# A change to a kernel

A Trainium2 kernel in raw Bass. Each change is traced through the code before it is run; then its result is given, and at the end why.

## The inputs

The reference program's inputs, by name, type and shape:

~~~text
x: float32 [32, 128, 128]
cond_256: float32 [32, 32]
L0_cond_Wq: float32 [128, 128]
L0_cond_Wk: float32 [128, 128]
L0_cond_Wv: float32 [128, 128]
L0_cond_Wo: float32 [128, 128]
L0_cond_g1w: float32 [128, 32]
L0_cond_g1b: float32 [128]
L0_cond_b1w: float32 [128, 32]
L0_cond_b1b: float32 [128]
L0_cond_g2w: float32 [128, 32]
L0_cond_g2b: float32 [128]
L0_cond_b2w: float32 [128, 32]
L0_cond_b2b: float32 [128]
L0_cond_gate_w: float32 [512, 128]
L0_cond_hid_w: float32 [512, 128]
L0_cond_out_w: float32 [128, 512]
~~~

## The kernel

This version passes the check below. Parts that the changes do not touch are left out, as marked.

~~~python
from contextlib import ExitStack
import concourse.bass as bass
from concourse import mybir
ALU = mybir.AluOpType
ACT = mybir.ActivationFunctionType
AX = mybir.AxisListType
F32 = mybir.dt.float32
F32R = mybir.dt.float32r
BF16 = mybir.dt.bfloat16
EPS = 1e-6
def bass_cond_transformer_block(
    nc: bass.Bass,
# ... lines 13 to 20 left out
):
    L, B, D = x.shape
    DT = cond.shape[0]
    H = 16
    DH = D // H
    HC = ffn_out_w.shape[1]
    NB = 4
    G = B // NB
    W = NB * L
    HALVES = 2
    HH = H // HALVES
    HQ = 4
    BEATS = 2 * NB
    BW = HALVES * HQ * L
    WIN = 2
    PB = NB // WIN
    PW = PB * L
    PIECES = WIN * HC
# ... lines 39 to 67 stand in the diff
            return ctx.enter_context(nc.sbuf_tensor(name, shape, dt))
        def bank(name, width=512):
            return ctx.enter_context(nc.psum_tensor(name, [128, width], F32))
        def sem(name):
            return ctx.enter_context(nc.semaphore(name))
# ... lines 73 to 76 left out
        ffn_in_s = sb("ffn_in_s", [D, 2, HC * 128])
        ffn_out_s = sb("ffn_out_s", [128, HC, D])
        qk_hi = sb("qk_hi", [D, 2, D], F32R)
        qk_lo = sb("qk_lo", [D, 2, D], F32R)
        ffn_hi = sb("ffn_hi", [D, 2, HC * 128], F32R)
        ffn_lo = sb("ffn_lo", [D, 2, HC * 128], F32R)
        mod = sb("mod", [D, 4, B])
# ... lines 84 to 90 stand in the diff
        ms1 = sb("ms1", [L, NB])
        inv1 = sb("inv1", [L, NB])
        xs1 = sb("xs1", [L, 2, NB, D])
# ... lines 94 to 108 stand in the diff
        o_s = sb("o_s", [L, D])
# ... lines 110 to 121 left out
        resid = sb("resid", [L, 2, NB, D])
# ... lines 123 to 130 stand in the diff
        s_modw, s_modb, s_attnw = sem("s_modw"), sem("s_modb"), sem("s_attnw")
        s_ffnin, s_ffnout = sem("s_ffnin"), sem("s_ffnout")
        s_stack = [sem(f"s_stack{u}") for u in range(NBUF)]
        s_shiftrow = [[sem(f"s_shiftrow{u}{b}") for b in range(NB)] for u in range(NBUF)]
        s_out = sem("s_out")
        s_ident0, s_ident, s_mhalf, s_nmax0, s_ones, s_table = (sem("s_ident0"), sem("s_ident"), sem("s_mhalf"),
                                                                sem("s_nmax0"), sem("s_ones"), sem("s_table"))
        s_zero = sem("s_zero")
        s_va0 = [sem(f"s_va0{u}") for u in range(VBUF)]
        s_onerows = [sem(f"s_onerows{u}") for u in range(NBUF)]
        s_zeroq, s_zerok = [sem(f"s_zeroq{u}") for u in range(NBUF)], [sem(f"s_zerok{u}") for u in range(NBUF)]
        s_modp, s_mod, s_whi, s_wlo = sem("s_modp"), sem("s_mod"), sem("s_whi"), sem("s_wlo")
        s_sq1 = sem("s_sq1")
# ... lines 144 to 152 stand in the diff
        s_ms2, s_inv2, s_xs2, s_xt2, s_xn2, s_hi2, s_lo2 = (sem("s_ms2"), sem("s_inv2"), sem("s_xs2"), sem("s_xt2"),
                                                            sem("s_xn2"), sem("s_hi2"), sem("s_lo2"))
        s_up, s_tanh, s_gated, s_h, s_y, s_resid, s_fin = (sem("s_up"), sem("s_tanh"), sem("s_gated"), sem("s_h"),
                                                           sem("s_y"), sem("s_resid"), sem("s_fin"))
        def buf(g):
            return g % NBUF
# ... lines 159 to 169 stand in the diff
            return slice((e * HQ + j) * L, (e * HQ + j + 1) * L)
        def due(T, first, n=1, every=1, since=0, floor=None):
            out = []
            for g in range(since, G):
                for i in range(n):
                    at = BEATS * g + first + every * i
# ... lines 176 to 203 stand in the diff
        @block.sync
        def _(sp):
            def stack_rows(g, dst, parts, part_of, part, ready):
# ... lines 207 to 246 stand in the diff
            sp.dma_start(x_s[:, W:2 * W], x_cols[:, W:2 * W]).then_inc(s_x[1], 16)
            sp.dma_start(attn_w_s[:], attn_w).then_inc(s_attnw, 16)
# ... lines 249 to 257 stand in the diff
                for g, half in due(T, MAXT, 2, HQ):
                    shift_rows(g, half)
                for g, _ in due(T, STACK, since=2):
                    stack(g)
            sp.wait_ge(s_out, 16 * WIN * G)
        @block.tensor
        def _(pe):
            def split_product(dst, w_hi, w_lo, v_hi, v_lo):
                pe.matmul(dst, w_hi, v_hi, start=True, stop=False)
                pe.matmul(dst, w_hi, v_lo, start=False, stop=False)
                return pe.matmul(dst, w_lo, v_hi, start=False, stop=True)
            def a_transpose(g, b, T=None):
                pe.wait_ge(s_xs1, g + 1)
                if T is not None:
                    if scores_in(T) is not None:
# ... lines 273 to 291 stand in the diff
                mm.then_inc(s_v, 1)
# ... lines 293 to 302 stand in the diff
                    half = slice(2 * n * L, 2 * (n + 1) * L)
                    pe.wait_ge(s_lo1, n + 1)
                    mm = split_product(key_dst(0)[:, half], qk_hi[:, 1, :], qk_lo[:, 1, :], xn1_hi[:, half],
                                       xn1_lo[:, half])
# ... lines 307 to 368 stand in the diff
                        mm = pe.matmul(pv[VW * j:VW * j + VW, (t % 2) * L:(t % 2 + 1) * L],
                                       va[vbuf(g)][:, t // 2, at:at + VW], p_s[:, (BEATS * g + t) % PBUF, pair_cols(e, j)],
                                       start=(e == 0), stop=(e == HALVES - 1))
                mm.then_inc(s_pv, 1)
            def c_tr2(g, i):
# ... lines 374 to 379 stand in the diff
            def c_tro(g, i):
                pe.wait_ge(s_o, NB * g + i + 1)
                pe.transpose(tok[:, 2 * L:3 * L], o_s[:], ident[:]).then_inc(s_oTp, 1)
# ... lines 383 to 392 left out
            def d_gate_up(g, p):
                w, ch = divmod(p, HC)
                if g == 0 and p == 0:
                    pe.wait_ge(s_wlo, 2)
                if ch == 0:
                    pe.wait_ge(s_lo2, NB * g + PB * (w + 1))
                n = PIECES * g + p
# ... lines 400 to 406 stand in the diff
                hi, lo = (x[:, PB * w:PB * (w + 1), :].rearrange("d b l -> d (b l)") for x in (xn2_hi, xn2_lo))
                split_product(ffn_dst(n)[:, 0:PW], ffn_hi[:, 0, cs], ffn_lo[:, 0, cs], hi, lo)
                split_product(ffn_dst(n)[:, PW:2 * PW], ffn_hi[:, 1, cs], ffn_lo[:, 1, cs], hi, lo).then_inc(s_up, 1)
            def d_out(g, w, half):
# ... lines 411 to 418 stand in the diff
                        pe.wait_ge(s_fin, WIN * g + w)
                pe.wait_ge(s_h, PIECES * g + HC * w + 2 * half + 2)
                for ch in (2 * half, 2 * half + 1):
# ... lines 422 to 432 left out
            for b in range(NB):
                a_transpose(0, b)
            first_key()
# ... lines 436 to 474 stand in the diff
                    for g, half in due(T, OUT + WSTEP * w, 2):
                        d_out(g, w, half)
                for g, i in due(T, WO, NB, 2):
                    c_wo(g, i)
# ... lines 479 to 486 stand in the diff
                    a_key(g)
                for g, _ in due(T, QUERY, since=2):
                    a_query(g)
        @block.scalar
        def _(act):
# ... lines 492 to 497 left out
            def a_norm(g, b):
                act.wait_ge(s_xt1, NB * g + b + 1)
                if b == 0 and g >= 3:
                    act.wait_ge(s_v, g - 2)
                    act.wait_ge(s_lo1, 2 * (g - 2))
                act.activation(xn1[:, g % 3, b, :], xt1_dst(g, b), ACT.Identity,
                               scale=mod[:, 0, bass.ds(g * NB + b, 1)],
                               bias=mod[:, 1, bass.ds(g * NB + b, 1)]).then_inc(s_xn1, 1)
            def a_values(g):
                act.wait_ge(s_v, g + 1)
                if g < VBUF:
                    act.wait_ge(s_va0[g], 3)
                else:
                    act.wait_ge(s_pv, BEATS * (g - VBUF + 1))
                heads = va[vbuf(g)][:].rearrange("l b (e q) -> l (b e) q", e=HALVES)[:, :, 0:HH * VW]
                act.activation(heads.rearrange("l n (h v) -> l n h v", v=VW)[:, :, :, 0:DH],
                               proj[:].rearrange("l (n h d) -> l n h d", h=HH, d=DH), ACT.Copy).then_inc(s_va, 1)
            def a_high(g, ready, src, dst, done):
# ... lines 516 to 525 stand in the diff
                if n >= PBUF:
                    act.wait_ge(s_pv, n - PBUF + 1)
                act.activation(p_s[:, n % PBUF, :], score[:], ACT.Exp, scale=SCALE).then_inc(s_exp, 1)
# ... lines 529 to 553 left out
            def zero_fill(dst, done):
                act.activation(dst, zero[:].to_broadcast([128, dst.shape[1]]), ACT.Copy).then_inc(done, 1)
            def stack_high_queries():
                act.wait_ge(s_qhi, 1)
# ... lines 558 to 571 stand in the diff
                act.activation(mod[:, i, :], tok[:, i * B:(i + 1) * B], ACT.Identity,
                               bias=mod_b_s[:, i:i + 1]).then_inc(s_mod, 1)
            act.wait_ge(s_mod, 4)
# ... lines 575 to 597 stand in the diff
                for g, _ in due(T, QUERY + 1, since=2):
                    a_high(g, s_q, query_dst(g), qp, s_qhi)
                for g, t in due(T, 0, BEATS):
# ... lines 601 to 608 stand in the diff
                    d_tanh(g, p)
                for g, _ in due(T, MEAN, since=4):
                    a_mean(g)
                for g, i in due(T, XT2, NB, 2):
# ... lines 613 to 622 stand in the diff
        def _(dve):
# ... lines 624 to 630 left out
            def a_hi(g, n):
                dve.wait_ge(s_xn1, NB * g + 2 * n + 2)
                if n == 0 and g > 0:
                    dve.wait_ge(s_q, g)
# ... lines 635 to 648 stand in the diff
                                  inv1[:].unsqueeze(2).to_broadcast([L, NB, D]), ALU.mult).then_inc(s_xs1, 1)
            def lo_first(n):
                dve.wait_ge(s_hi1, n + 1)
                at = slice(2 * n * L, 2 * (n + 1) * L)
                dve.tensor_tensor(xn1_lo[:, at], xn1[:, 0, 2 * n:2 * n + 2, :].rearrange("d b l -> d (b l)"),
                                  xn1_hi[:, at].bitcast(F32), ALU.subtract).then_inc(s_lo1, 1)
            def b_max(g, t):
                dve.wait_ge(s_raw, BEATS * g + t + 1)
                if t == 0:
# ... lines 658 to 678 stand in the diff
                heads = tok[:, 0:2 * L].rearrange("l (q v) -> l q v", v=VW)
                dve.reciprocal(rden[:].rearrange("l (q e) -> l q e", e=HALVES),
                               heads[:, :, DEN:DEN + HALVES]).then_inc(s_rden, 1)
# ... lines 682 to 719 left out
            def d_final(g, w):
                dve.wait_ge(s_y, 2 * WIN * g + 2 * w + 2)
                dve.wait_ge(s_resid, WIN * g + w + 1)
                dve.tensor_tensor(x_s[:, window_cols(g, w)], out_dst(g, w)[:, 0:PB * D],
                                  resid[:, g % 2, PB * w:PB * (w + 1), :].rearrange("l b d -> l (b d)"),
# ... lines 725 to 732 stand in the diff
            scale_first(0)
            a_mean(1)
            dve.wait_ge(s_attnw, 16)
            dve.tensor_copy(qk_hi[:], attn_w_s[:, 0:2, :]).then_inc(s_whi, 1)
            for n in range(2):
# ... lines 738 to 758 stand in the diff
                for g, w in due(T, FINAL, WIN, WSTEP):
                    d_final(g, w)
                for g, i in due(T, X1, NB, 2):
                    c_x1(g, i)
# ... lines 763 to 782 stand in the diff
        def _(pool):
# ... lines 784 to 796 left out
            def a_lo(g, n):
                pool.wait_ge(s_hi1, 2 * g + n + 1)
                if n == 0 and g > 0:
                    pool.wait_ge(s_q, g)
# ... lines 801 to 812 stand in the diff
                if n > 0:
# ... lines 814 to 834 left out
            def zero_keys(u):
# ... lines 836 to 841 stand in the diff
                    heads = va[u][:, :, e * HH * VW:(e + 1) * HH * VW].rearrange("l b (h v) -> l b h v", v=VW)
                    pool.memset(heads[:, :, :, DEN + e:DEN + e + 1], 1.0).then_inc(s_va0[u], 1)
            pool.memset(mhalf[:], -0.5).then_inc(s_mhalf, 1)
            pool.memset(ident[:], 0.0).then_inc(s_ident0, 1)
# ... lines 846 to 854 left out
            a_inv(0)
# ... lines 856 to 876 stand in the diff
                    d_scale(g, i)
                for g, i in due(T, HI2, NB, 2):
# ... lines 879 to 889 stand in the diff
                    a_inv(g)
                for g, _ in due(T, SCALE1, since=4):
                    a_scale(g)
def kernel(x, cond_256, L0_cond_Wq, L0_cond_Wk, L0_cond_Wv, L0_cond_Wo, L0_cond_g1w, L0_cond_g1b, L0_cond_b1w,
           L0_cond_b1b, L0_cond_g2w, L0_cond_g2b, L0_cond_b2w, L0_cond_b2b, L0_cond_gate_w, L0_cond_hid_w,
           L0_cond_out_w):
    import numpy as np
    import concourse.bacc as bacc
    from concourse.bass_utils import run_bass_kernel_spmd
# ... lines 899 to 906 stand in the diff
    arrays = {
        "x": x.transpose(1, 0, 2),
# ... lines 909 to 915 stand in the diff
    arrays = {f"in_{n}": np.ascontiguousarray(a) for n, a in arrays.items()}
    nc = bacc.Bacc("TRN2", target_bir_lowering=False, num_devices=1)
    aps = [nc.dram_tensor(n, a.shape, mybir.dt.from_np(a.dtype), kind="ExternalInput").ap() for n, a in arrays.items()]
    batch, length, _ = x.shape
# ... lines 920 to 923 left out
~~~

## The check

Each version is built for the chip and then run in the instruction-level simulator with its race detector on. The run must end, and the outputs must be finite and agree with the reference within bounds. A version can fail by a data race, a semaphore race, a deadlock, NaN or inf, wrong values, a read of memory that it has not written, or a refusal by the build. The simulator fills memory that was never written with NaN and refuses most reads of bytes that still belong to an earlier tile.

## Change 1, to the kernel above

~~~diff
--- before.py
+++ after.py
@@ -39,29 +39,32 @@
     VW = 32
     VROW = HH * VW + DH
     DEN = HALVES * DH
-    PARTS = 3
-    Q_PART = [0, 0, 0, 1, 1, 2]
-    K_PART = [0, 1, 2, 0, 1, 0]
+    PARTS = 2
+    TILES = 4
+    TROWS = 32
+    STRIDE = 4
+    Q_PART = [0, 0, 1]
+    K_PART = [0, 1, 0]
     NBUF = 3
     VBUF = 2
     PBUF = 3
     MB = NB // 2
     MROWS = H * MB
-    HALF_ROWS = 64
-    RAW_ROWS = 62
+    RAW_ROWS = TROWS - 1
     SHIFT = RAW_ROWS
     STK = 16 * 2 * len(Q_PART)
     SCALE = float(DH) ** -0.5
     assert D == 128 and L == 128 and W == 512 and B % (2 * NB) == 0 and H * DH == D and HC == 4
     MEAN, INV1, SCALE1, XT1, HI1 = -30, -28, -26, -23, -15
-    VALUE, KEY, QUERY = -2, -14, -13
+    VALUE, KEY, QUERY = -7, -14, -13
     STACK = -12
-    RAW, MAXT = -7, -3
+    RAW, MAXT = -5, -2
+    APART = 3
     PV = 1
     OT, TR2, NORM, TRO, WO, X1, INV2, XT2, HI2, RESID = 2, 2, 2, 3, 3, 4, 5, 6, 7, 6
     FFN, OUT, FINAL, WSTEP = 10, 15, 17, HC + 1
     LAST = BEATS * (G - 1) + FINAL + WSTEP
-    SPREAD = BEATS * G + RAW + 1 - FFN
+    SPREAD = BEATS * G + MAXT + 1 - FFN
     ctx = ExitStack()
     with ctx:
         def sb(name, shape, dt=F32):
@@ -84,7 +87,7 @@
         ident = sb("ident", [128, 128])
         mhalf = sb("mhalf", [128, NB])
         zero = sb("zero", [128, 1])
-        ones = sb("ones", [H * NB, L], BF16)
+        ones = sb("ones", [H * NB, L])
         x_s = sb("x_s", [L, B * D])
         sqx = sb("sqx", [L, NB, D])
         sq1 = sb("sq1", [L, NB])
@@ -94,15 +97,14 @@
         xn1 = sb("xn1", [D, 3, NB, L])
         xn1_hi = sb("xn1_hi", [D, W], F32R)
         xn1_lo = sb("xn1_lo", [D, W], F32R)
-        qp = sb("qp", [D, 2, PARTS, W], BF16)
-        kp = sb("kp", [D, 2, PARTS, W], BF16)
-        q_rest = sb("q_rest", [D, W])
-        k_rest = sb("k_rest", [D, W])
-        qs = [sb(f"qs{u}", [128, HH, W], BF16) for u in range(NBUF)]
-        ks = [sb(f"ks{u}", [128, HH, W], BF16) for u in range(NBUF)]
+        qp = sb("qp", [D, 2, PARTS, W], F32R)
+        kp = sb("kp", [D, 2, PARTS, W], F32R)
+        qs = [sb(f"qs{u}", [128, HQ, W], F32R) for u in range(NBUF)]
+        ks = [sb(f"ks{u}", [128, HQ, W], F32R) for u in range(NBUF)]
         va = [sb(f"va{u}", [L, NB, HALVES * VROW]) for u in range(VBUF)]
         nmax = [sb(f"nmax{u}", [L, 2 * 128]) for u in range(2)]
-        shift = sb("shift", [MROWS, 2, 2, L], BF16)
+        shift = sb("shift", [MROWS, 2, L], F32R)
+        shift_first = sb("shift_first", [H, MB, L], F32R)
         p_s = sb("p_s", [L, PBUF, BW])
         ot_s = sb("ot_s", [128, 2, 2 * L])
         rden = sb("rden", [L, H])
@@ -123,8 +125,8 @@
         score = bank("score", BW)
         raw = bank("raw", BW)
         pv = bank("pv")
-        tok = bank("tok")
-        ffn = bank("ffn")
+        aux = bank("aux", 1024)
+        ffn, tok = aux[:, 0:512], aux[:, 512:1024]
         proj = bank("proj")
         s_x = [sem("s_xin0"), sem("s_xin1")]
         s_xrest = sem("s_xrest")
@@ -144,9 +146,10 @@
         s_ms1, s_inv1, s_xs1, s_xt1, s_xn1, s_hi1, s_lo1 = (sem("s_ms1"), sem("s_inv1"), sem("s_xs1"), sem("s_xt1"),
                                                             sem("s_xn1"), sem("s_hi1"), sem("s_lo1"))
         s_v, s_va = sem("s_v"), sem("s_va")
-        s_q, s_qhi, s_qrest, s_qmid, s_qlo = sem("s_q"), sem("s_qhi"), sem("s_qrest"), sem("s_qmid"), sem("s_qlo")
-        s_k, s_khi, s_krest, s_kmid, s_klo = sem("s_k"), sem("s_khi"), sem("s_krest"), sem("s_kmid"), sem("s_klo")
-        s_raw, s_max, s_maxT, s_shi, s_slo = sem("s_raw"), sem("s_max"), sem("s_maxT"), sem("s_shi"), sem("s_slo")
+        s_q, s_qhi, s_qlo = sem("s_q"), sem("s_qhi"), sem("s_qlo")
+        s_k, s_khi, s_klo = sem("s_k"), sem("s_khi"), sem("s_klo")
+        s_raw, s_max, s_maxT, s_shift = sem("s_raw"), sem("s_max"), sem("s_maxT"), sem("s_shift")
+        s_maxT0, s_shift0 = sem("s_maxT0"), sem("s_shift0")
         s_score, s_exp, s_pv, s_ot, s_tr2, s_rden = (sem("s_score"), sem("s_exp"), sem("s_pv"), sem("s_ot"),
                                                      sem("s_tr2"), sem("s_rden"))
         s_o, s_oTp, s_oT, s_wo, s_x1 = sem("s_o"), sem("s_oTp"), sem("s_oT"), sem("s_wo"), sem("s_x1")
@@ -159,11 +162,12 @@
         def stacked(g):
             return STK * (g // NBUF + 1)
         def shifted(g):
-            return 32 * (g // NBUF + 1)
+            return 16 * (g // NBUF + 1)
         def vbuf(g):
             return g % VBUF
-        def tile_rows(e, n):
-            return slice(HALF_ROWS * e, HALF_ROWS * e + n)
+        def tile_rows(e, t, n):
+            at = TROWS * (2 * (t % 2) + e)
+            return slice(at, at + n)
         def batch_cols(t):
             return slice((t // 2) * L, (t // 2) * L + L)
         def pair_cols(e, j):
@@ -176,28 +180,26 @@
                     if T == (at if floor is None else max(at, floor)):
                         out.append((g, i))
             return out
-        def early(g):
-            return g == 2
         def xt1_dst(g, b):
             if g < 2:
                 return (score[:, 0:L], score[:, 512:512 + L], raw[:, 0:L], raw[:, 512:512 + L])[b]
-            return (tok, ffn)[b % 2][:, 0:L] if early(g) else score[:, (b % 2) * 512:(b % 2) * 512 + L]
+            return score[:, (b % 2) * 512:(b % 2) * 512 + L]
         def raw_dst(g, t):
-            return score if g == 0 and t % 2 and t < HQ else raw
+            return (raw, score, aux, raw, aux, raw, aux, raw)[t] if g == 0 else raw
+        def raw_free(g, t):
+            return BEATS * g + t if g > 0 else (0, 0, 0, 1, 3, 4, 5, 6)[t]
+        def first_maxT(b):
+            return proj[0:H, 0:L] if b == 0 else pv[0:H, 3 * L:4 * L]
         def key_dst(g):
-            return pv if g == 1 else proj
+            return pv[:] if g == 1 else proj[:]
         def query_dst(g):
-            return (ffn, tok, proj)[min(g, 2)]
+            return ffn if g == 0 else proj[:]
         def ffn_dst(n):
-            return ffn[:] if n < SPREAD else (raw[:, 0:512], raw[:, 512:1024], ffn[:])[(n - SPREAD) % 3]
+            return ffn if n < SPREAD else (raw[:, 0:512], raw[:, 512:1024], ffn)[(n - SPREAD) % 3]
         def out_dst(g, w):
             return score[:, 0:512] if g == G - 1 and w == WIN - 1 else proj[:]
         def scores_in(T):
             return T if 0 <= T < BEATS * G else None
-        def raws_in(T):
-            if T < 2:
-                return [(0, BEATS - 2 + T)]
-            return due(T, RAW, BEATS)
         def window_cols(g, w):
             return bass.ds(g * W + w * PB * D, PB * D)
         block = ctx.enter_context(nc.Block())
@@ -207,40 +209,37 @@
                 sp.wait_ge(ready, g + 1)
                 for r in range(len(part_of)):
                     if part_of[r] == part:
-                        sp.dma_start(dst[buf(g)][r::DH, :, :].rearrange("p h w -> p (h w)"),
-                                     parts[:, g % 2, part, :]).then_inc(s_stack[buf(g)], 16)
+                        sp.dma_start(dst[buf(g)][r::STRIDE, :, :].rearrange("p j w -> p (j w)").bitcast(F32),
+                                     parts[:, g % 2, part, :].bitcast(F32)).then_inc(s_stack[buf(g)], 16)
             def shift_rows(g, half):
+                sp.wait_ge(s_shift, 2 * g + half if g > 0 else half)
                 for b in range(MB):
-                    for i, ready in enumerate((s_shi, s_slo)):
-                        sp.wait_ge(ready, 2 * g + half + 1)
-                        sp.dma_start(qs[buf(g)][SHIFT + i::HALF_ROWS, :, (MB * half + b) * L:(MB * half + b + 1) * L],
-                                     shift[H * b:H * (b + 1), half, i, :]).then_inc(
-                                         s_shiftrow[buf(g)][MB * half + b], 16)
+                    sp.dma_start(qs[buf(g)][SHIFT::TROWS, :, (MB * half + b) * L:(MB * half + b + 1) * L].bitcast(F32),
+                                 shift[H * b:H * (b + 1), half, :].bitcast(F32)).then_inc(
+                                     s_shiftrow[buf(g)][MB * half + b], 16)
+            def first_shift_rows(b):
+                sp.wait_ge(s_shift0, b + 1)
+                sp.dma_start(qs[0][SHIFT::TROWS, :, b * L:(b + 1) * L].bitcast(F32),
+                             shift_first[:, b, :].bitcast(F32)).then_inc(s_shiftrow[0][b], 16)
             def store(g, w):
                 sp.wait_ge(s_fin, WIN * g + w + 1)
                 sp.dma_start(out.rearrange("l b d -> l (b d)")[:, window_cols(g, w)],
                              x_s[:, window_cols(g, w)]).then_inc(s_out, 16)
+            def one_rows(g):
+                sp.wait_ge(s_zeroq[g], 1)
+                sp.wait_ge(s_zerok[g], 1)
+                sp.wait_ge(s_ones, 1)
+                sp.dma_start(ks[g][SHIFT::TROWS, :, :].rearrange("p j w -> p (j w)").bitcast(F32),
+                             ones[:]).then_inc(s_onerows[g], 16)
             def stack(g):
                 if g >= NBUF:
                     sp.wait_ge(s_score, BEATS * (g - NBUF + 1))
                 else:
-                    sp.wait_ge(s_zeroq[g], 1)
-                    sp.wait_ge(s_zerok[g], 1)
-                    sp.wait_ge(s_ones, 1)
-                    for i in range(2):
-                        sp.dma_start(ks[g][SHIFT + i::HALF_ROWS, :, :].rearrange("p h w -> p (h w)"),
-                                     ones[:]).then_inc(s_onerows[g], 16)
+                    one_rows(g)
                 stack_rows(g, ks, kp, K_PART, 0, s_khi)
-                if g == 0:
-                    stack_rows(g, ks, kp, K_PART, 1, s_kmid)
-                    stack_rows(g, ks, kp, K_PART, 2, s_klo)
-                    stack_rows(g, qs, qp, Q_PART, 1, s_qmid)
-                else:
-                    stack_rows(g, qs, qp, Q_PART, 0, s_qhi)
-                    stack_rows(g, ks, kp, K_PART, 1, s_kmid)
-                    stack_rows(g, ks, kp, K_PART, 2, s_klo)
-                    stack_rows(g, qs, qp, Q_PART, 1, s_qmid)
-                stack_rows(g, qs, qp, Q_PART, 2, s_qlo)
+                stack_rows(g, ks, kp, K_PART, 1, s_klo)
+                stack_rows(g, qs, qp, Q_PART, 0, s_qhi)
+                stack_rows(g, qs, qp, Q_PART, 1, s_qlo)
             x_cols = x.rearrange("l b d -> l (b d)")
             sp.dma_start(x_s[:, 0:W], x_cols[:, 0:W]).then_inc(s_x[0], 16)
             sp.dma_start(mod_b_s[:], mod_b).then_inc(s_modb, 16)
@@ -249,9 +248,17 @@
             sp.dma_start(ffn_in_s[:], ffn_in_w).then_inc(s_ffnin, 16)
             sp.dma_start(ffn_out_s[:], ffn_out_w).then_inc(s_ffnout, 16)
             sp.dma_start(x_s[:, 2 * W:], x_cols[:, 2 * W:]).then_inc(s_xrest, 16)
-            stack(0)
-            stack(1)
-            shift_rows(0, 0)
+            one_rows(0)
+            one_rows(1)
+            stack_rows(0, ks, kp, K_PART, 0, s_khi)
+            stack_rows(0, ks, kp, K_PART, 1, s_klo)
+            stack_rows(0, qs, qp, Q_PART, 1, s_qlo)
+            stack_rows(1, ks, kp, K_PART, 0, s_khi)
+            first_shift_rows(0)
+            stack_rows(1, ks, kp, K_PART, 1, s_klo)
+            stack_rows(1, qs, qp, Q_PART, 0, s_qhi)
+            stack_rows(1, qs, qp, Q_PART, 1, s_qlo)
+            first_shift_rows(1)
             for T in range(LAST + 1):
                 for g, w in due(T, FINAL, WIN, WSTEP):
                     store(g, w)
@@ -273,19 +280,21 @@
                         pe.wait_ge(s_exp, T + 1)
                 elif g == 1:
                     pe.wait_ge(s_xn1, b + 1)
-                elif early(g):
-                    pe.wait_ge(s_xn1, NB * g + max(b - 1, 0))
-                    pe.wait_ge(s_qrest, 2)
+                elif g == 2:
+                    if b < 2:
+                        pe.wait_ge(s_max, 2)
+                    else:
+                        pe.wait_ge(s_xn1, NB * g + b - 1)
                 pe.transpose(xt1_dst(g, b), xs1[:, g % 2, b, :], ident[:]).then_inc(s_xt1, 1)
             def a_values(g):
                 pe.wait_ge(s_xn1, NB * (g + 1))
                 if g == 0:
                     pe.wait_ge(s_attnw, 16)
-                    pe.wait_ge(s_krest, 1)
+                    pe.wait_ge(s_klo, 1)
                 else:
-                    pe.wait_ge(s_qrest, min(g + 2, G))
+                    pe.wait_ge(s_qlo, g + 1)
                 if g >= 3:
-                    pe.wait_ge(s_fin, WIN * (g - 3) + 2)
+                    pe.wait_ge(s_fin, WIN * (g - 3) + 1)
                 for b in range(NB):
                     mm = pe.matmul(proj[:, b * L:(b + 1) * L], xn1[:, g % 3, b, :], attn_w_s[:, 2, :],
                                    start=True, stop=True)
@@ -293,10 +302,8 @@
             def a_key(g):
                 pe.wait_ge(s_lo1, 2 * (g + 1))
                 if g > 1:
-                    pe.wait_ge(s_va, g - 1)
-                if g > 3:
-                    pe.wait_ge(s_fin, WIN * (g - 4) + 1)
-                split_product(key_dst(g)[:], qk_hi[:, 1, :], qk_lo[:, 1, :], xn1_hi[:], xn1_lo[:]).then_inc(s_k, 1)
+                    pe.wait_ge(s_va, g)
+                split_product(key_dst(g), qk_hi[:, 1, :], qk_lo[:, 1, :], xn1_hi[:], xn1_lo[:]).then_inc(s_k, 1)
             def first_key():
                 pe.wait_ge(s_wlo, 1)
                 for n in range(2):
@@ -307,62 +314,96 @@
                 mm.then_inc(s_k, 1)
             def a_query(g):
                 if g == 1:
-                    pe.wait_ge(s_mod, 4)
+                    pe.wait_ge(s_shift0, 1)
                 elif g > 1:
-                    pe.wait_ge(s_krest, g + 1)
-                split_product(query_dst(g)[:], qk_hi[:, 0, :], qk_lo[:, 0, :], xn1_hi[:], xn1_lo[:]).then_inc(s_q, 1)
-            def b_raw(g, t):
+                    pe.wait_ge(s_klo, g + 1)
+                split_product(query_dst(g), qk_hi[:, 0, :], qk_lo[:, 0, :], xn1_hi[:], xn1_lo[:]).then_inc(s_q, 1)
+            def raw_ready(g, t):
                 if t == 0:
                     pe.wait_ge(s_stack[buf(g)], stacked(g))
-                if g == 0:
+                    if g < NBUF:
+                        pe.wait_ge(s_onerows[g], 16)
+                if g == 0 and t == 0:
+                    pe.wait_ge(s_xn1, 2 * NB)
+                if g == 0 and t == 2:
+                    pe.wait_ge(s_qlo, 1)
+                if raw_free(g, t) > 0:
+                    pe.wait_ge(s_max, raw_free(g, t))
+                if g > 0 and t % HQ == 0:
+                    pe.wait_ge(s_shift, 2 * g - 1 + t // HQ)
+            def raw_pair(g, t, e, j):
+                return pe.matmul(raw_dst(g, t)[:, pair_cols(e, j)],
+                                 qs[buf(g)][tile_rows(e, t, RAW_ROWS), j, batch_cols(t)],
+                                 ks[buf(g)][tile_rows(e, t, RAW_ROWS), j, batch_cols(t)], start=True, stop=True)
+            def score_ready(g, t):
+                if g == 0 and t < HQ:
+                    if t % 2 == 0:
+                        pe.wait_ge(s_shiftrow[0][t // 2], 16)
                     if t == 0:
-                        pe.wait_ge(s_xn1, 2 * NB)
-                    if t > HQ:
-                        pe.wait_ge(s_max, t)
-                    elif t >= 2:
-                        pe.wait_ge(s_max, t - 1)
-                else:
-                    pe.wait_ge(s_max, BEATS * g + t)
-                for j in range(HQ):
-                    for e in range(HALVES):
-                        h8 = HQ * (t % 2) + j
-                        mm = pe.matmul(raw_dst(g, t)[:, pair_cols(e, j)],
-                                       qs[buf(g)][tile_rows(e, RAW_ROWS), h8, batch_cols(t)],
-                                       ks[buf(g)][tile_rows(e, RAW_ROWS), h8, batch_cols(t)], start=True, stop=True)
-                mm.then_inc(s_raw, 1)
-            def b_maxT(g, half):
-                pe.wait_ge(s_max, BEATS * g + HQ * (half + 1))
-                if g == 0 and half == 0:
-                    pe.wait_ge(s_nmax0, 2)
-                    pe.wait_ge(s_krest, 2)
-                pe.transpose(pv[:, 3 * L:4 * L], nmax[g % 2][:, half * 128:half * 128 + 128],
-                             ident[:]).then_inc(s_maxT, 1)
-            def c_score(g, t):
-                if t % 2 == 0:
+                        pe.wait_ge(s_max, 2)
+                        pe.wait_ge(s_shift0, 1)
+                        pe.wait_ge(s_xn1, 3 * NB)
+                elif t % 2 == 0:
                     pe.wait_ge(s_shiftrow[buf(g)][t // 2], shifted(g))
-                if t == 0 and g < NBUF:
-                    pe.wait_ge(s_onerows[g], 32)
-                if g == 0 and t == 0:
-                    pe.wait_ge(s_max, HQ)
                 for f, b in due(BEATS * g + t - 1, XT1, NB, 2, since=3):
                     pe.wait_ge(s_xn1, NB * f + b + 1)
                 if BEATS * g + t > 0:
                     pe.wait_ge(s_exp, BEATS * g + t)
+            def score_pair(g, t, e, j):
+                return pe.matmul(score[:, pair_cols(e, j)],
+                                 ks[buf(g)][tile_rows(e, t, TROWS), j, batch_cols(t)],
+                                 qs[buf(g)][tile_rows(e, t, TROWS), j, batch_cols(t)], start=True, stop=True)
+            def b_raw(g, t):
+                raw_ready(g, t)
                 for j in range(HQ):
                     for e in range(HALVES):
-                        h8 = HQ * (t % 2) + j
-                        mm = pe.matmul(score[:, pair_cols(e, j)],
-                                       ks[buf(g)][tile_rows(e, HALF_ROWS), h8, batch_cols(t)],
-                                       qs[buf(g)][tile_rows(e, HALF_ROWS), h8, batch_cols(t)], start=True, stop=True)
+                        mm = raw_pair(g, t, e, j)
+                mm.then_inc(s_raw, 1)
+            def b_raw_two(g, t):
+                raw_ready(g, t)
+                raw_ready(g, t + 1)
+                for j in range(HQ):
+                    for e in range(HALVES):
+                        first = raw_pair(g, t, e, j)
+                        if j == HQ - 1 and e == HALVES - 1:
+                            first.then_inc(s_raw, 1)
+                        second = raw_pair(g, t + 1, e, j)
+                second.then_inc(s_raw, 1)
+            def c_score(g, t):
+                score_ready(g, t)
+                for j in range(HQ):
+                    for e in range(HALVES):
+                        mm = score_pair(g, t, e, j)
                 mm.then_inc(s_score, 1)
+            def c_score_and_raw(g, t, f, r):
+                score_ready(g, t)
+                raw_ready(f, r)
+                for j in range(HQ):
+                    for e in range(HALVES):
+                        mm = score_pair(g, t, e, j)
+                        if j == HQ - 1 and e == HALVES - 1:
+                            mm.then_inc(s_score, 1)
+                        nn = raw_pair(f, r, e, j)
+                nn.then_inc(s_raw, 1)
+            def b_maxT(g, half):
+                pe.wait_ge(s_max, BEATS * g + HQ * (half + 1))
+                pe.transpose(raw[:, 0:L], nmax[g % 2][:, half * 128:half * 128 + 128],
+                             ident[:]).then_inc(s_maxT, 1)
+            def b_first_maxT(b):
+                pe.wait_ge(s_max, 2 * (b + 1))
+                if b == 0:
+                    pe.wait_ge(s_va, 1)
+                else:
+                    pe.wait_ge(s_klo, 2)
+                pe.transpose(first_maxT(b), nmax[0][:, H * b:H * (b + 1)], ident[:]).then_inc(s_maxT0, 1)
             def c_pv(g, t, T):
                 if t == 0:
                     pe.wait_ge(s_va, g + 1)
                 pe.wait_ge(s_exp, BEATS * g + t + 1)
                 for f, i in due(T - 1, XT2, NB, 2):
                     pe.wait_ge(s_xn2, NB * f + i + 1)
-                for f, half in due(T - 1, MAXT, 2, HQ):
-                    pe.wait_ge(s_slo, 2 * f + half + 1)
+                if T == 1:
+                    pe.wait_ge(s_shift0, MB)
                 for e in range(HALVES):
                     for j in range(HQ):
                         at = e * HH * VW + (HQ * (t % 2) + j) * VW
@@ -374,6 +415,8 @@
                 pe.wait_ge(s_ot, NB * g + i + 1)
                 if NB * g + i > 0:
                     pe.wait_ge(s_x1, NB * g + i)
+                else:
+                    pe.wait_ge(s_max, BEATS - 1)
                 for r in range(2):
                     mm = pe.transpose(tok[:, r * L:(r + 1) * L], ot_s[:, i % 2, r * L:(r + 1) * L], ident[:])
                 mm.then_inc(s_tr2, 1)
@@ -400,7 +443,7 @@
                 if 0 < n < SPREAD:
                     pe.wait_ge(s_h, n)
                 elif SPREAD <= n < SPREAD + 2:
-                    pe.wait_ge(s_max, BEATS * G)
+                    pe.wait_ge(s_shift, 2 * G - 1)
                 elif n >= SPREAD + 2:
                     pe.wait_ge(s_h, n - 2)
                 cs = slice(ch * 128, ch * 128 + 128)
@@ -411,8 +454,8 @@
                 if g == 0 and w == 0 and half == 0:
                     pe.wait_ge(s_ffnout, 16)
                 if half == 0:
-                    pe.wait_ge(s_qrest, min(g + 4 + w, G))
-                    pe.wait_ge(s_va, min(g + 3, G))
+                    pe.wait_ge(s_qlo, min(g + 4 + w, G))
+                    pe.wait_ge(s_va, min(g + 3 + w, G))
                     if g == G - 1 and w == WIN - 1:
                         pe.wait_ge(s_exp, BEATS * G)
                     elif g + w > 0:
@@ -436,39 +479,34 @@
             a_query(0)
             for b in range(NB):
                 a_transpose(1, b)
+            a_values(0)
+            b_raw_two(0, 0)
             a_key(1)
+            b_raw_two(0, 2)
+            b_first_maxT(0)
+            for b in range(NB):
+                a_transpose(2, b)
             a_query(1)
-            b_raw(0, 0)
-            b_raw(0, 1)
-            b_raw(0, 2)
-            b_raw(0, 3)
-            b_raw(0, 4)
-            b_maxT(0, 0)
-            a_transpose(2, 0)
-            a_transpose(2, 1)
-            b_raw(0, 5)
-            a_transpose(2, 2)
-            a_transpose(2, 3)
             for T in range(LAST + 1):
                 for g, t in due(T, 0, BEATS):
-                    c_score(g, t)
-                for g, i in due(T - 1, TR2, NB, 2):
-                    if T - 1 < FFN:
-                        c_tr2(g, i)
+                    if T >= APART and due(T, RAW, BEATS):
+                        c_score_and_raw(g, t, *due(T, RAW, BEATS)[0])
+                    else:
+                        c_score(g, t)
                 if T == 0:
-                    a_values(0)
-                for g, t in raws_in(T):
-                    b_raw(g, t)
+                    b_first_maxT(1)
+                    b_raw_two(0, HQ)
                 for g, t in due(T, PV, BEATS):
                     c_pv(g, t, T)
+                if 0 < T < APART:
+                    for g, t in due(T, RAW, BEATS):
+                        b_raw(g, t)
                 for g, i in due(T, TRO, NB, 2):
                     c_tro(g, i)
                 for g, p in due(T, FFN, PIECES):
                     d_gate_up(g, p)
                 for g, half in due(T, MAXT, 2, HQ):
                     b_maxT(g, half)
-                if T == 1:
-                    b_raw(1, 0)
                 for g, b in due(T, XT1, NB, 2, since=3):
                     a_transpose(g, b, T)
                 for w in range(WIN):
@@ -479,8 +517,7 @@
                 for g, i in due(T, XT2, NB, 2):
                     d_xt2(g, i, T)
                 for g, i in due(T, TR2, NB, 2):
-                    if T >= FFN:
-                        c_tr2(g, i)
+                    c_tr2(g, i)
                 for g, _ in due(T, VALUE, since=1):
                     a_values(g)
                 for g, _ in due(T, KEY, since=2):
@@ -516,10 +553,7 @@
                 act.wait_ge(ready, g + 1)
                 if g > 1:
                     act.wait_ge(s_stack[buf(g - 2)], stacked(g - 2))
-                act.activation(dst[:, g % 2, 0, :], src[:], ACT.Copy).then_inc(done, 1)
-            def a_middle(g, ready, rest, dst, done):
-                act.wait_ge(ready, g + 1)
-                act.activation(dst[:, g % 2, 1, :], rest[:], ACT.Copy).then_inc(done, 1)
+                act.activation(dst[:, g % 2, 0, :], src, ACT.Copy).then_inc(done, 1)
             def c_exp(g, t):
                 n = BEATS * g + t
                 act.wait_ge(s_score, n + 1)
@@ -558,14 +592,14 @@
                 act.wait_ge(s_zeroq[0], 1)
                 for r in range(len(Q_PART)):
                     if Q_PART[r] == 0:
-                        act.dma_start(qs[0][r::DH, :, :].rearrange("p h w -> p (h w)"),
-                                      qp[:, 0, 0, :]).then_inc(s_stack[0], 16)
+                        act.dma_start(qs[0][r::STRIDE, :, :].rearrange("p j w -> p (j w)").bitcast(F32),
+                                      qp[:, 0, 0, :].bitcast(F32)).then_inc(s_stack[0], 16)
             act.dma_start(mod_w_s[:], mod_w).then_inc(s_modw, 16)
             act.dma_start(cond_s[:], cond).then_inc(s_modw, 16)
             act.wait_ge(s_mhalf, 1)
             act.activation(th[:, 0, 0:NB], mhalf[:], ACT.Exp).then_inc(s_table, 1)
             act.wait_ge(s_zero, 1)
-            zero_fill(qs[1][:].rearrange("d h w -> d (h w)").bitcast(F32), s_zeroq[1])
+            zero_fill(qs[1][:].rearrange("d j w -> d (j w)"), s_zeroq[1])
             act.wait_ge(s_modp, 1)
             act.wait_ge(s_modb, 16)
             for i in range(4):
@@ -575,23 +609,18 @@
             for b in range(NB):
                 a_norm(0, b)
             a_high(0, s_k, key_dst(0), kp, s_khi)
-            a_middle(0, s_krest, k_rest, kp, s_kmid)
             a_high(0, s_q, query_dst(0), qp, s_qhi)
-            a_norm(1, 0)
-            a_norm(1, 1)
-            a_middle(0, s_qrest, q_rest, qp, s_qmid)
-            a_norm(1, 2)
-            a_norm(1, 3)
             stack_high_queries()
-            a_high(1, s_k, key_dst(1), kp, s_khi)
-            a_high(1, s_q, query_dst(1), qp, s_qhi)
-            a_middle(1, s_krest, k_rest, kp, s_kmid)
+            for b in range(NB):
+                a_norm(1, b)
+            a_values(0)
             a_mean(2)
             zero_fill(va[1][:].rearrange("l b v -> l (b v)"), s_va0[1])
-            a_middle(1, s_qrest, q_rest, qp, s_qmid)
+            a_high(1, s_k, key_dst(1), kp, s_khi)
             a_mean(3)
             for b in range(NB):
                 a_norm(2, b)
+            a_high(1, s_q, query_dst(1), qp, s_qhi)
             for T in range(LAST + 1):
                 for g, _ in due(T, KEY + 1, since=2):
                     a_high(g, s_k, key_dst(g), kp, s_khi)
@@ -601,8 +630,6 @@
                     c_exp(g, t)
                 for g, i in due(T, OT, NB, 2):
                     c_ot(g, i)
-                for g, _ in due(T, KEY + 1, since=2):
-                    a_middle(g, s_krest, k_rest, kp, s_kmid)
                 for g, i in due(T, TRO, NB, 2):
                     c_oT(g, i)
                 for g, p in due(T, FFN, PIECES):
@@ -613,10 +640,6 @@
                     d_norm(g, i)
                 for g, b in due(T, XT1, NB, 2, since=3):
                     a_norm(g, b)
-                for g, _ in due(T, QUERY + 1, since=2):
-                    a_middle(g, s_qrest, q_rest, qp, s_qmid)
-                if T == 0:
-                    a_values(0)
                 for g, _ in due(T, VALUE, since=1):
                     a_values(g)
         @block.vector
@@ -635,14 +658,10 @@
                     dve.wait_ge(s_lo1, 2 * g)
                 dve.tensor_copy(xn1_hi[:, 2 * n * L:2 * (n + 1) * L],
                                 xn1[:, g % 3, 2 * n:2 * n + 2, :].rearrange("d b l -> d (b l)")).then_inc(s_hi1, 1)
-            def a_rest(g, src, parts, rest, high, lowest, done):
+            def a_low(g, src, parts, high, done):
                 dve.wait_ge(high, g + 1)
-                if g > 0:
-                    dve.wait_ge(lowest, g)
-                dve.tensor_tensor(rest[:], src[:], parts[:, g % 2, 0, :], ALU.subtract).then_inc(done, 1)
-            def lowest_first(rest, parts, mid, done):
-                dve.wait_ge(mid, 1)
-                dve.tensor_tensor(parts[:, 0, 2, :], rest[:], parts[:, 0, 1, :], ALU.subtract).then_inc(done, 1)
+                dve.tensor_tensor(parts[:, g % 2, 1, :], src, parts[:, g % 2, 0, :].bitcast(F32),
+                                  ALU.subtract).then_inc(done, 1)
             def scale_first(g):
                 dve.wait_ge(s_inv1, g + 1)
                 dve.tensor_tensor(xs1[:, g], x_s[:, g * W:(g + 1) * W].rearrange("l (b d) -> l b d", b=NB),
@@ -658,21 +677,21 @@
                     if g == 0:
                         dve.wait_ge(s_nmax0, 2)
                     if g >= 2:
-                        dve.wait_ge(s_maxT, 2 * (g - 1))
+                        dve.wait_ge(s_maxT, 2 * (g - 1) - 1)
                 at = 128 * (t // HQ) + H * (t // 2 % MB)
-                heads = nmax[g % 2][:, at:at + H].rearrange("l (e q j) -> l e q j", e=HALVES, q=2)
-                dve.tensor_reduce(heads[:, :, t % 2, :],
+                heads = nmax[g % 2][:, at:at + H].rearrange("l (q e j) -> l q e j", e=HALVES, q=2)
+                dve.tensor_reduce(heads[:, t % 2, :, :],
                                   raw_dst(g, t)[:].rearrange("l (e j m) -> l e j m", e=HALVES, j=HQ),
                                   AX.X, ALU.max, negate=True).then_inc(s_max, 1)
             def b_shift(g, half):
-                dve.wait_ge(s_maxT, 2 * g + half + 1)
+                dve.wait_ge(s_maxT, 2 * g + half)
                 if g > 0:
                     for b in range(MB):
                         dve.wait_ge(s_shiftrow[buf(g - 1)][MB * half + b], shifted(g - 1))
-                dve.tensor_copy(shift[:, half, 0, :], pv[0:MROWS, 3 * L:4 * L]).then_inc(s_shi, 1)
-                dve.wait_ge(s_shi, 2 * g + half + 1)
-                dve.tensor_tensor(shift[:, half, 1, :], pv[0:MROWS, 3 * L:4 * L], shift[:, half, 0, :],
-                                  ALU.subtract).then_inc(s_slo, 1)
+                dve.tensor_copy(shift[:, half, :], raw[0:MROWS, 0:L]).then_inc(s_shift, 1)
+            def b_first_shift(b):
+                dve.wait_ge(s_maxT0, b + 1)
+                dve.tensor_copy(shift_first[:, b, :], first_maxT(b)).then_inc(s_shift0, 1)
             def c_norm(g, i):
                 n = NB * g + i
                 dve.wait_ge(s_tr2, n + 1)
@@ -725,8 +744,6 @@
                                   ALU.add).then_inc(s_fin, 1)
             def zero_queries(u):
                 dve.memset(qs[u][:].bitcast(F32), 0.0).then_inc(s_zeroq[u], 1)
-            def zero_values(u):
-                dve.memset(va[u][:], 0.0).then_inc(s_va0[u], 1)
             dve.memset(ones[:], 1.0).then_inc(s_ones, 1)
             zero_queries(0)
             a_mean(0)
@@ -738,21 +755,22 @@
                 a_hi(0, n)
                 lo_first(n)
             scale_first(1)
-            a_rest(0, key_dst(0), kp, k_rest, s_khi, s_klo, s_krest)
-            a_rest(0, query_dst(0), qp, q_rest, s_qhi, s_qlo, s_qrest)
+            a_low(0, key_dst(0), kp, s_khi, s_klo)
+            a_low(0, query_dst(0), qp, s_qhi, s_qlo)
             a_hi(1, 0)
-            lowest_first(q_rest, qp, s_qmid, s_qlo)
             a_hi(1, 1)
             dve.wait_ge(s_ffnin, 16)
             dve.tensor_copy(ffn_hi[:], ffn_in_s[:]).then_inc(s_whi, 1)
-            zero_values(0)
-            a_rest(1, key_dst(1), kp, k_rest, s_khi, s_klo, s_krest)
             b_max(0, 0)
             b_max(0, 1)
-            a_rest(1, query_dst(1), qp, q_rest, s_qhi, s_qlo, s_qrest)
+            a_low(1, key_dst(1), kp, s_khi, s_klo)
+            b_first_shift(0)
             b_max(0, 2)
             b_max(0, 3)
-            b_shift(0, 0)
+            a_low(1, query_dst(1), qp, s_qhi, s_qlo)
+            a_hi(2, 0)
+            a_hi(2, 1)
+            b_first_shift(1)
             b_max(0, 4)
             b_max(0, 5)
             for T in range(LAST + 1):
@@ -763,20 +781,19 @@
                 for g, i in due(T, HI2, NB, 2):
                     d_hi(g, i)
                 for g, _ in due(T, QUERY + 1, since=2):
-                    a_rest(g, query_dst(g), qp, q_rest, s_qhi, s_qlo, s_qrest)
+                    a_low(g, query_dst(g), qp, s_qhi, s_qlo)
                 for g, _ in due(T, KEY + 1, since=2):
-                    a_rest(g, key_dst(g), kp, k_rest, s_khi, s_klo, s_krest)
-                for g, t in raws_in(T):
-                    b_max(g, t)
+                    a_low(g, key_dst(g), kp, s_khi, s_klo)
+                if T > 0:
+                    for g, t in due(T, RAW, BEATS):
+                        b_max(g, t)
                 for g, half in due(T, MAXT, 2, HQ):
                     b_shift(g, half)
-                if T == 1:
-                    b_max(1, 0)
                 for g, p in due(T, FFN, PIECES):
                     d_hidden(g, p)
                 for g, i in due(T, NORM, NB, 2):
                     c_norm(g, i)
-                for g, _ in due(T, HI1, since=2):
+                for g, _ in due(T, HI1, since=3):
                     a_hi(g, 0)
                     a_hi(g, 1)
         @block.gpsimd
@@ -801,12 +818,6 @@
                 at = slice(2 * n * L, 2 * (n + 1) * L)
                 pool.tensor_tensor(xn1_lo[:, at], xn1[:, g % 3, 2 * n:2 * n + 2, :].rearrange("d b l -> d (b l)"),
                                    xn1_hi[:, at].bitcast(F32), ALU.subtract).then_inc(s_lo1, 1)
-            def a_lowest(g, rest, parts, mid, done):
-                pool.wait_ge(mid, g + 1)
-                if g > 1:
-                    pool.wait_ge(s_stack[buf(g - 2)], stacked(g - 2))
-                pool.tensor_tensor(parts[:, g % 2, 2, :], rest[:], parts[:, g % 2, 1, :],
-                                   ALU.subtract).then_inc(done, 1)
             def d_inv(g, i):
                 n = NB * g + i
                 pool.wait_ge(s_ms2, n + 1)
@@ -836,6 +847,8 @@
                 pool.memset(ks[u][:].bitcast(F32), 0.0).then_inc(s_zerok[u], 1)
             def zero_queries(u):
                 pool.memset(qs[u][:].bitcast(F32), 0.0).then_inc(s_zeroq[u], 1)
+            def zero_values(u):
+                pool.memset(va[u][:], 0.0).then_inc(s_va0[u], 1)
             def surround_values(u):
                 pool.wait_ge(s_va0[u], 1)
                 for e in range(HALVES):
@@ -856,21 +869,21 @@
             pool.wait_ge(s_whi, 1)
             pool.tensor_tensor(qk_lo[:], attn_w_s[:, 0:2, :], qk_hi[:].bitcast(F32), ALU.subtract).then_inc(s_wlo, 1)
             a_inv(1)
-            a_lowest(0, k_rest, kp, s_kmid, s_klo)
+            zero_values(0)
+            surround_values(0)
             a_lo(1, 0)
             a_lo(1, 1)
-            pool.wait_ge(s_whi, 2)
-            pool.tensor_tensor(ffn_lo[:], ffn_in_s[:], ffn_hi[:].bitcast(F32), ALU.subtract).then_inc(s_wlo, 1)
-            a_lowest(1, k_rest, kp, s_kmid, s_klo)
             a_inv(2)
             a_scale(2)
-            a_lowest(1, q_rest, qp, s_qmid, s_qlo)
-            surround_values(0)
             a_inv(3)
+            a_lo(2, 0)
+            a_lo(2, 1)
             a_scale(3)
             zero_queries(2)
             zero_keys(2)
             surround_values(1)
+            pool.wait_ge(s_whi, 2)
+            pool.tensor_tensor(ffn_lo[:], ffn_in_s[:], ffn_hi[:].bitcast(F32), ALU.subtract).then_inc(s_wlo, 1)
             for T in range(LAST + 1):
                 for g, i in due(T, INV2, NB, 2):
                     d_inv(g, i)
@@ -879,11 +892,7 @@
                     d_lo(g, i)
                 for g, w in due(T, RESID, WIN, HC):
                     d_resid(g, w)
-                for g, _ in due(T, KEY + 1, since=2):
-                    a_lowest(g, k_rest, kp, s_kmid, s_klo)
-                for g, _ in due(T, QUERY + 1, since=2):
-                    a_lowest(g, q_rest, qp, s_qmid, s_qlo)
-                for g, _ in due(T, HI1, since=2):
+                for g, _ in due(T, HI1, since=3):
                     a_lo(g, 0)
                     a_lo(g, 1)
                 for g, _ in due(T, INV1, since=4):
@@ -899,8 +908,8 @@
     heads, dim = 16, 128
     x, cond = np.asarray(x), np.asarray(cond_256)
     wq, wk, wv, wo = (np.asarray(w) for w in (L0_cond_Wq, L0_cond_Wk, L0_cond_Wv, L0_cond_Wo))
-    def half_dim_head(w):
-        return w.reshape(2, heads // 2, dim // heads, dim).transpose(0, 2, 1, 3).reshape(dim, dim)
+    def tile_dim_slot(w):
+        return w.reshape(2, 2, heads // 4, dim // heads, dim).transpose(1, 0, 3, 2, 4).reshape(dim, dim)
     def pair_rows(w):
         return w.reshape(2, 2, heads // 4, dim // heads, dim).transpose(1, 2, 0, 3, 4).reshape(dim, dim)
     hid = np.asarray(L0_cond_gate_w).shape[0]
@@ -909,7 +918,7 @@
         "cond": cond.T,
         "mod_w": np.stack([np.asarray(w).T for w in (L0_cond_g1w, L0_cond_b1w, L0_cond_g2w, L0_cond_b2w)], axis=1),
         "mod_b": np.stack([np.asarray(b) for b in (L0_cond_g1b, L0_cond_b1b, L0_cond_g2b, L0_cond_b2b)], axis=1),
-        "attn_w": np.stack([half_dim_head(wq).T, half_dim_head(wk).T, wv.T, pair_rows(wo.T)], axis=1),
+        "attn_w": np.stack([tile_dim_slot(wq).T, tile_dim_slot(wk).T, wv.T, pair_rows(wo.T)], axis=1),
         "ffn_in_w": np.stack([np.asarray(L0_cond_gate_w).T, np.asarray(L0_cond_hid_w).T], axis=1),
         "ffn_out_w": np.asarray(L0_cond_out_w).T.reshape(hid // 128, 128, dim).transpose(1, 0, 2),
     }
~~~

### Trace

1. Hunks in order.
- Constants: two parts, three row kinds, tiles of 32 rows, `STRIDE` 4, `RAW_ROWS = SHIFT = 31`, `STK = 96`. `VALUE`, `RAW`, `MAXT`, `SPREAD` and `APART` change.
- SBUF: `ones`, `qp`, `kp`, `qs`, `ks` and `shift` become 4-byte, `shift_first` is new, and the rests go.
- PSUM: `tok` and `ffn` become slices of `aux`.
- Semaphores: `s_shift`, `s_maxT0` and `s_shift0` are new.
- Helpers: `shifted`, `tile_rows`, destinations, `raw_free`.
- SP: row DMAs and preamble order.
- PE: waits, paired raw/score issue, early shifts, loop order.
- ACT, DVE and Pool: middle and lowest passes go; group 2 high/low moves into the preamble.
- Host: weight permutation.

2. Space. `qs` and `ks` stay 8 KiB each (8·512·2 = 4·512·4). `qp` and `kp` gain 2 KiB each, the rests free 2 KiB each, `ones` gains 256 B and `shift_first` adds 1 KiB. PSUM is score 2, raw 2, pv 1, aux 2, proj 1 = 8 banks. Growth is small.

3. Do the layouts agree? `dst[r::4]` has 32 rows of 2048; the source is 128 rows of 512, so destination row k takes source partitions 4k..4k+3. Tile k//8, dim k%8 and slot j follow. `transpose(1, 0, 3, 2, 4)` yields (q, e, dim, j), and `tile_rows` starts at `32*(2*(t%2)+e)`: the same order. The rows form hi·hi, hi·lo and lo·hi. Row 31 = 4·7+3 is not among r = 0..2, so it is free for the shift. `nmax` is written as (q e j), so 16 transposed rows map onto `[4, 4, 128]`. `ones` has 64·128 = 8192 values for 4·2048.

4. Are the new operands legal? HWDGE cannot cast, and the Trainium skill's DMA page says a float32r destination always casts. Every stack, shift and one-row DMA has a float32 view on both sides, which closes that. Matmul start rows are 0/32/64/96. `a_low` takes one PSUM input. Rounding the shift to float32r is harmless to softmax: one value per query is shared by the keys, and it multiplies exact ones.

5. Could row tiles collide in a bank? In one product e=0 fills bank 0 and e=1 bank 1. `b_raw_two` places t and t+1 in raw/score, aux/raw, aux/raw. In `c_score_and_raw`, r = T+5 modulo 8 has opposite parity to t, with a different tensor too. Successive scores are separated by `s_exp`, successive raws in one tensor by `s_max`. No pair of tiles shares a bank in flight.

6. Raw destinations for group 0. t=0 and 1 wait `s_xn1` 8, so the group 1 transposes have been read. t=2 takes aux after `s_qlo` 1 (the query in `ffn`); `mod` out of `tok` was finished before any norm. t=3 (raw) waits `s_max` 1; t=4 (aux) 3; t=5 (raw) 4; t=6 (aux) 5; t=7 (raw) 6. Each equals the previous reader's index plus one. `tok` is next written by `c_tr2(0, 0)`, which waits `s_max` 7, meaning t=6 has been read.

7. Early shifts. `a_values(0)` writes proj after `s_klo` 1. `b_first_maxT(0)` overwrites it after `s_va` 1, and `a_query(1)` after `s_shift0` 1. `b_first_maxT(1)` uses pv after `s_klo` 2; `c_pv` at T=1 waits `s_shift0` 2, replacing the removed `s_slo` wait.

8. Does the preamble cycle? PE: values 0, raws 0/1, key 1, raws 2/3, first maxT, transposes 2, query 1. DVE's `a_low(1, key)` needs ACT's key copy, which follows `a_values(0)`; PE has already issued both products. `b_first_shift(0)` then frees query 1. ACT's norms of group 2 need transposes 2, after Pool's `a_scale(2)`; Pool before it needs only `s_hi1` 4 and `s_q` 1. `a_low(1, query)` follows ACT's query copy, then `a_hi(2, 0)` may proceed.
SP reaches `first_shift_rows(0)` before anything needing query 1. It waits for the second shift only after stacking group 1, while PE's T=0 score needs only the first. No cycle appears.

9. Stack counts. Group 0: SP sends 2+1+1 DMAs and ACT 2, six in all = 96. Group 1: 2+1+2+1 = 96. `s_onerows` reaches 16. Scores t=0 and t=2 wait row semaphores 0 and 1. `shift_rows(0, 1)` supplies 2 and 3. Zeroing precedes the rows: `one_rows` waits `s_zeroq` and `s_zerok`, and ACT waits `s_zeroq[0]`. The printed lines omit the first calls of `zero_keys`.

10. `s_maxT` numbering skips (0,0): (0,1) gives 1, (1,0) gives 2, (g,h) gives 2g+h, as `b_shift` waits. In raw, (0,1) is transposed at T=2 after `s_max` 8; raw(1,0) at T=3 waits `s_shift` 1. raw(g,4) waits 2g, the count of (g,0). `b_max` for g=2 waits `s_maxT` 1, so `nmax[0]` has been read. The final `s_shift` is 2G-1, waited for by pieces `SPREAD` and `SPREAD+1`. `SPREAD` falls at T=8G-1, after the last transpose at 8G-6. Piece `SPREAD+2` waits `s_h` `SPREAD`, so `ffn` is free.

11. Shared proj. Modulo 8 the order is out w0 (7,0), values (1), key (2), query (3), out w1 (4,5). Values g waits `s_qlo` g+1 and `s_fin` 2(g-3)+1, exactly out(g-3,0). Key g waits `s_va` g, query g waits `s_klo` g+1. Out(h,w) waits `s_qlo` h+4+w and `s_va` h+3+w. For h=0, w=1 at T=20: query 4 was at 19 and values 3 at 17, giving 5 and 4. The windows match.

12. Loop progress. `raw_ready` stands before the score matmuls, but its needs come from T-1: raw(1,0) at T=3 needs `s_max` 8 and `s_shift` 1, both DVE work of T=2. Raws: 4 and 5 at T=0, 6 at T=1, 7 at T=2, then paired through 8G-6; DVE skips T=0 and takes 6 at T=1, so counts agree. `c_tr2` now always closes T, waiting for ACT's `c_ot` of that T, which needs PE's earlier `c_pv`. It also orders the next `c_pv` after the pv read. `d_xt2` is not printed, and its waits cannot be checked.

13. Moved group 2: `a_hi(2)` waits `s_q` 2 before overwriting `xn1_hi`, key 2 at T=2 waits `s_lo1` 6, and both loops start at `since=3`. `zero_values(0)` precedes `surround_values(0)` on Pool, and ACT waits `s_va0[0]` 3. Parts g%2 are reused only after ACT's `s_stack` wait, which `a_low` inherits through `high`.

14. Forecast: no fault follows from the printed lines. The riskiest new access is the max transpose into raw between raw products, closed by `pe.wait_ge(s_shift, 2 * g - 1 + t // HQ)`. The remaining doubt lies in unseen waits and in the builder's view of float32r operands filled by DMA, on which the Trainium skill does not say more. A pass is expected.

Verdict before the run: it passes the check (chance of passing: 82 in 100).

### Result

The version passed the check. It also gave the right result on a Trainium2 chip.

## Why change 1 passed

A near version failed with a data race:

~~~text
PsumBankConflict: PSUM bank conflict (core 0): DVE READ(score) and the earlier PE WRITE(score) both use PSUM bank 0, partitions 0-31, and nothing orders them: the earlier instruction is PE instruction #62 and engine DVE is only synchronized with PE instructions through #61.
Prior Instruction I-328 :  PE Matmult wait:S[s_max]>=2 out=[dt.float32@score_set:[[1024, 128], [1, 128]]] in=[dt.float32@ident_set:[[128, 128], [1, 128]], dt.float32@xs1_set:[[1024, 128], [1, 128]]] start_tensor_calc=True stop_tensor_calc=True is_transpose=True tile_size=(128, 128) tile_position=(0, 0)  update:S[s_xt1]++1
[cut]
~~~

From that version to this one (the hunks that bear on the fault; 7 others are left out):

~~~diff
--- before.py
+++ after.py
@@ -190,5 +190,5 @@
             return BEATS * g + t if g > 0 else (0, 0, 0, 1, 3, 4, 5, 6)[t]
         def first_maxT(b):
-            return score[0:H, 256:256 + L] if b == 0 else pv[0:H, 3 * L:4 * L]
+            return proj[0:H, 0:L] if b == 0 else pv[0:H, 3 * L:4 * L]
         def key_dst(g):
             return pv[:] if g == 1 else proj[:]
@@ -315,5 +315,5 @@
             def a_query(g):
                 if g == 1:
-                    pe.wait_ge(s_va, 1)
+                    pe.wait_ge(s_shift0, 1)
                 elif g > 1:
                     pe.wait_ge(s_klo, g + 1)
@@ -386,9 +388,11 @@
             def b_maxT(g, half):
                 pe.wait_ge(s_max, BEATS * g + HQ * (half + 1))
-                pe.transpose(pv[:, 3 * L:4 * L], nmax[g % 2][:, half * 128:half * 128 + 128],
+                pe.transpose(raw[:, 0:L], nmax[g % 2][:, half * 128:half * 128 + 128],
                              ident[:]).then_inc(s_maxT, 1)
             def b_first_maxT(b):
                 pe.wait_ge(s_max, 2 * (b + 1))
-                if b == 1:
+                if b == 0:
+                    pe.wait_ge(s_va, 1)
+                else:
                     pe.wait_ge(s_klo, 2)
                 pe.transpose(first_maxT(b), nmax[0][:, H * b:H * (b + 1)], ident[:]).then_inc(s_maxT0, 1)
~~~

The easiest break was the new home of the first max transpose. `b_first_maxT(0)` is issued just before `a_transpose(2, b)`, whose b=0 and b=1 trips write the two score banks. The DVE copy in `b_first_shift(0)` waits only for `s_maxT0` 1, so it can still be reading when the next PE instruction runs.

The near version placed that result in `score[0:H, 256:256 + L]`, bank 0. `a_transpose(2, 0)` writes `score[:, 0:L]` in the same bank after `s_xs1` 3 and `s_max` 2, neither of which covers the copy. The message shows this: PE #62, waiting `s_max>=2`, writes score while DVE is synchronized only through #61, which is the first max transpose. Different columns do not help, because the PSUM rule goes by bank and 32-partition quadrant; both the skill page and the message say so.

Here `first_maxT(0)` is `proj[0:H, 0:L]`. `pe.wait_ge(s_va, 1)` in `b_first_maxT` holds it until ACT has read the values, and `pe.wait_ge(s_shift0, 1)` in `a_query(1)` keeps the next proj write behind the DVE copy. The group 2 transposes go to score and no longer touch the copied bank. The other waits that moved between the two versions have no failing run of their own.

The trace in hindsight. The forecast was right. Step 7 bears on it: it follows proj from `a_values(0)` through `s_va` 1 and `s_shift0` 1 to `a_query(1)`, which are the waits that guard the new home of the first max transpose, though it does not set the copy against the group 2 transposes. Step 8 says "Pool before it needs only `s_hi1` 4 and `s_q` 1". False: Pool also passes `pool.wait_ge(s_whi, 1)` before `a_scale(2)`, and `a_inv(2)`, whose body is left out, stands in front of it. Step 12 says that `c_tr2` "now always closes T". False as worded: the loops for `a_values`, `a_key` and `a_query` follow it in the same T; its wait for `s_ot` still stands before the next `c_pv`. Steps 9 and 12 name left-out lines: the first calls of `zero_keys`, and `d_xt2`. The pass settles the doubt about float32r operands filled by DMA, and the chip run gave the right result.

To carry over. When a small PSUM result is moved into a bank that other work uses, find the next PE write to any column of that bank in the same quadrant and check that it waits for the reader's semaphore, not only for older readers.
